# A change to a kernel

A Trainium2 kernel in raw Bass. Each change is traced through the code before it is run; then its result is given, and at the end why.

## The inputs

From the reference program:

~~~python
kernel_name = 'mk_adaln_ffn_d2_seqx_r8_70a462'
~~~

The reference program's inputs, by name, type and shape:

~~~text
x: float32 [128, 32, 256]
itok_B_1_198: int32 [128]
itok_Bx257_0_4111: int32 [128, 257]
itok_B_37_3939: int32 [128]
L0_cond_weights: float32 [200, 32, 32]
L0_ffn_gate_weight: float32 [8, 256]
L0_ffn_gate_lora_A: float32 [16, 256]
L0_ffn_gate_lora_B: float32 [8, 16]
L0_ffn_gate_up_proj: float32 [8, 256, 256]
L0_ffn_down_proj: float32 [8, 128, 256]
L0_ffn_gup_lora_A: float32 [8, 16, 256]
L0_ffn_gup_lora_B: float32 [8, 256, 16]
L0_ffn_down_lora_A: float32 [8, 16, 128]
L0_ffn_down_lora_B: float32 [8, 256, 16]
L1_cond_Wq: float32 [256, 256]
L1_cond_Wk: float32 [128, 256]
L1_cond_Wv: float32 [128, 256]
L1_cond_Wo: float32 [256, 256]
L1_cond_q_norm_scale: float32 [32]
L1_cond_k_norm_scale: float32 [32]
L1_cond_k_blocks: float32 [4112, 4, 16, 32]
L1_cond_v_blocks: float32 [4112, 4, 16, 32]
L1_ffn_w_router: float32 [2, 256]
L1_ffn_w_fc: float32 [2, 1024, 256]
L1_ffn_w_proj: float32 [2, 256, 1024]
~~~

## The kernel

This version passes the check below. Parts that the changes do not touch are left out, as marked.

~~~python
from contextlib import ExitStack
import numpy as np
import concourse.bass as bass
from concourse import mybir
from concourse.alu_op_type import AluOpType as ALU
F32 = mybir.dt.float32
I32 = mybir.dt.int32
ACT = mybir.ActivationFunctionType
AX = mybir.AxisListType
P = 128
B, T, D = 128, 32, 256
NT = B * T // P
BT = P // T
E0, I0, R0 = 8, 128, 16
E1, H1 = 2, 1024
N0 = (2 * B * T + E0 * (P - 1)) // P + 1
N1 = (B * T + E1 * (P - 1)) // P
H, G, HD = 8, 4, 32
KW = G * HD
BLK, NBLK, NPHYS = 16, 257, 4112
WIN = 128
NR = 11
NE = 3
KR = NR * BLK // 2
NK = 2 * KR
NH = H + G
QK = NH * HD
SCALE = 256.0 ** -0.5
EPS = 1e-6
BIG = 65536.0
TWO_PI = 2 * np.pi
# ... lines 32 to 34 left out
def constants():
    at, cols, n = {}, [], 0
    p = np.arange(P)
    def put(name, a):
        nonlocal n
        a = np.broadcast_to(np.asarray(a, np.float32), (P, np.shape(a)[-1]))
        at[name] = (n, n + a.shape[1])
        cols.append(a)
        n += a.shape[1]
# ... lines 44 to 56 left out
    put("pair", np.tile(np.arange(8), NR)[None, :])
# ... lines 58 to 62 left out
    def __init__(self, eng, sem):
        self.eng, self.sem, self.base, self.n = eng, sem, 0, 0
    def link(self, ins):
        self.n += 1
        ins.then_inc(self.sem, 1)
        self.eng.wait_ge(self.sem, self.base + self.n)
    def enter(self, k, per_round):
        self.start = self.base + self.n
        self.base, self.n, self.per_round = self.start + k * per_round, 0, per_round
    def leave(self, rounds):
        assert self.n == self.per_round, (self.n, self.per_round)
        self.base, self.n = self.start + rounds * self.per_round, 0
class Step:
    def __init__(self, s, r, q, n, unroll, full):
        self.s, self.r, self.q, self.n, self.unroll, self.full = s, r, q, n, unroll, full
    def has(self, off):
        return self.full or 0 <= self.s + off < self.n
    def slot(self, off=0):
        return (self.q + off) % self.unroll
    def turn(self, off=0):
        return self.r + (self.q + off) // self.unroll
def skewed(eng, n, unroll, lead, lag, chain=None, per_round=0):
    rounds = (n - lead - lag) // unroll
    for s in range(-lead, lag):
        yield Step(s, s // unroll, s % unroll, n, unroll, False)
    with eng.Fori(0, rounds) as k:
        if chain:
            chain.enter(k, per_round)
        for u in range(lag, lag + unroll):
            yield Step(k * unroll + u, k + u // unroll, u % unroll, n, unroll, True)
        if chain:
            chain.leave(rounds)
    for s in range(lag + rounds * unroll, n + lag):
        yield Step(s, s // unroll, s % unroll, n, unroll, False)
def wait(eng, sem, value):
    if isinstance(value, int):
        if value <= 0:
            return
    else:
        assert value.min_val >= 1, value.min_val
    eng.wait_ge(sem, value)
def col(ap, i, n=1):
    return ap[:, bass.ds(i, n)]
def build(nc, at, x, kv_lens, table, cond, consts, cond_w, gate_t, gate_a, gate_bt, gup, down, gup_a, gup_bt,
          down_a, down_bt, wqkv, wo, norm_scale, cache, router1, fc, proj, out):
    with ExitStack() as ctx:
        def sb(name, shape, dt=F32):
            return ctx.enter_context(nc.sbuf_tensor(name, shape, dt))
        def dram(name, shape):
            return nc.dram_tensor(name, shape, F32, kind="Internal").ap()
        def sem(name):
            return ctx.enter_context(nc.semaphore(name))
        def sems(name, n):
            return [sem(f"{name}{i}") for i in range(n)]
        bank = [ctx.enter_context(nc.psum_tensor(f"bank{i}", [P, 512], F32)) for i in range(8)]
        cw_dram = dram("cond_w_by_batch", [B * T, T])
        slots0 = dram("slots0_in", [N0 * P, D])
        slots0_out = dram("slots0_out", [N0 * P, D])
        x1_dram = dram("x1_rows", [B * T, D])
        copies = dram("written_blocks", [NE * B * BLK, 2 * KW])
# ... lines 123 to 125 left out
        rows = sb("rows", [P, NT * D])
        qt = sb("qt", [P, NT * 2 * P])
        experts = sb("experts", [P, 8192])
        kvring = sb("kvring", [KR, 8 * 4 * KW])
        work = sb("work", [P, 10240])
        wqkv_sb = sb("wqkv_sb", [P, 2 * 512])
        wo_sb = sb("wo_sb", [P, 2 * D])
# ... lines 133 to 145 left out
        guard = sb("guard", [P, 1])
        angle_i = sb("angle_i", [P, NT * 16], I32)
        entry_i = sb("entry_i", [P, NE], I32)
        dest_i = sb("dest_i", [P, NT], I32)
        read_i = sb("read_i", [KR, 2 * B], I32)
        delta = sb("delta", [P, B])
        logit0 = sb("logit0", [P, NT * E0])
        logit1 = sb("logit1", [P, NT * E1])
        route = sb("route", [P, 9 * 256])
        slot_i = sb("slot_i", [P, 3 * NT], I32)
# ... lines 156 to 159 left out
        def c(name):
            a, b = at[name]
            return cst[:, a:b]
        ident = c("ident")
# ... lines 164 to 190 left out
        os_ = [work[:, 2304 + k * 256:2560 + k * 256] for k in range(4)]
        s2_in, s2_out = sems("slot_tile_in", 4), sems("slot_tile_stored", 4)
        s2_t, s2_tc, s2_g, s2_sg, s2_a, s2_ta, s2_tac, s2_d, s2_dc = (sem("l0_" + n) for n in (
            "turned", "turned_copied", "gate_up", "silu", "hidden", "hidden_turned", "hidden_turned_copied",
            "down", "down_copied"))
# ... lines 196 to 198 left out
        qkv = [work[:, 4096 + k * 512:4608 + k * 512] for k in range(4)]
        x1t = [work[:, 6144 + k * 256:6400 + k * 256] for k in range(2)]
        sq = [work[:, 6656 + k * 384:7040 + k * 384] for k in range(2)]
        xn, xg, rc, rs = (work[:, 7424 + k * 384:7808 + k * 384] for k in range(4))
        x1a = work[:, 8960:9216]
        ms, sd, rinv = ([work[:, 9216 + k * 32 + j * 16:9228 + k * 32 + j * 16] for j in range(2)] for k in range(3))
        s3_og, s3_x, s3_st, s3_sc = sems("experts_out_in", 4), sems("x_in", 4), sems("x1_stored", 4), sems("kv_scattered", 4)
        s3_c, s3_t, s3_tc, s3_q, s3_sq, s3_v, s3_ms, s3_sd, s3_xn, s3_qk, s3_tq, s3_tqc = (sem("qkv_" + n) for n in (
            "combined", "turned", "turned_copied", "projected", "squared", "v_copied", "mean_square", "root",
            "normed", "roped", "q_turned", "q_turned_copied"))
        kv = [kvring[:, k * 512:k * 512 + 512] for k in range(8)]
        qbd = [work[:, k * 1024:k * 1024 + 1024] for k in range(2)]
        kt = [work[:, 2048 + k * 176:2224 + k * 176] for k in range(2)]
        dist = [work[:, 2400 + k * 176:2576 + k * 176] for k in range(2)]
        pen = [work[:, 2752 + k * 176:2928 + k * 176] for k in range(2)]
        sc = [work[:, 3104 + k * 352:3456 + k * 352] for k in range(2)]
        pr = [work[:, 3808 + k * 352:4160 + k * 352] for k in range(2)]
        pn = [work[:, 4512 + k * 352:4864 + k * 352] for k in range(2)]
        pt = [work[0:KR, 5216 + k * 512:5728 + k * 512] for k in range(2)]
        ot = [work[:, 6240 + k * 256:6496 + k * 256] for k in range(2)]
        mx, ng, sm, ri = ([work[:, 6752 + k * 8 + j * 4:6754 + k * 8 + j * 4] for j in range(2)] for k in range(4))
        junk = [work[:, 6784 + k * 256:7040 + k * 256] for k in range(2)]
        s4_in = sems("cache_rows_in", 8)
# ... lines 222 to 248 left out
        copies_pairs = copies.rearrange("(n r) f -> n (r f)", r=2)
        cache_blocks = cache.rearrange("(n r) f -> n (r f)", r=BLK)
        cache_pairs = cache.rearrange("(n r) f -> n (r f)", r=2)
# ... lines 252 to 258 left out
        def stage3_drained(eng):
            eng.wait_ge(s3_tq, NT)
            for k in range(4):
                eng.wait_ge(s3_st[k], 16 * NT // 4)
                eng.wait_ge(s3_sc[k], 16 * NT // 4)
        @block.sync
        def _(sp):
# ... lines 266 to 285 left out
            for st in skewed(sp, N0, 4, 3, 5):
                if st.has(3):
                    wait(sp, s2_t, st.s)
                    sp.dma_start(xs[st.slot(3)], slots0[bass.ds((st.s + 3) * P, P), :]).then_inc(s2_in[st.slot(3)], 16)
                if st.has(-1):
                    sp.wait_ge(s2_dc, st.s)
                    sp.dma_start(slots0_out[bass.ds((st.s - 1) * P, P), :], os_[st.slot(-1)]).then_inc(
                        s2_out[st.slot(-1)], 16)
# ... lines 294 to 329 left out
        def _(pool):
            def gather(dst, src, index, done, bound=None):
                kw = {} if bound is None else {"bounds_check": bound, "oob_is_err": False}
                pool.indirect_dma_start(dst, None, src, bass.IndirectOffsetOnAxis(ap=index, axis=0), **kw).then_inc(done, 16)
            def scatter(dst, src, index, done, bound=None):
                kw = {} if bound is None else {"bounds_check": bound, "oob_is_err": False}
                pool.indirect_dma_start(dst, bass.IndirectOffsetOnAxis(ap=index, axis=0), src, None, **kw).then_inc(done, 16)
# ... lines 337 to 349 left out
            for i in range(NT):
                for j in range(2):
                    scatter(slots0, rows[:, i * D:i * D + D], slot_i[:, j * NT + i:j * NT + i + 1], s_sc0)
            pool.wait_ge(s_idx, 1)
            for b in range(8):
                gather(kv[b], cache_pairs, read_i[:, b:b + 1], s4_in[b], NPHYS * 8 - 1)
            for k in range(4):
                pool.wait_ge(s2_out[k], 16 * ((N0 + 3 - k) // 4))
            for i in range(NT + 3):
                if i < NT:
# ... lines 360 to 362 left out
                if i >= 3:
                    pool.wait_ge(s3_qk, i - 2)
                    pool.wait_ge(s3_v, i - 2)
                    scatter(copies, qkv[(i - 3) % 4][:, 2 * P:512], dest_i[:, i - 3:i - 2], s3_sc[(i - 3) % 4],
                            NE * B * BLK - 1)
            for k in range(4):
                pool.wait_ge(s3_sc[k], 16 * NT // 4)
            for b in range(B + 2):
                if 8 <= b < B:
                    pool.wait_ge(s4_pv, b - 7)
                    gather(kv[b % 8], cache_pairs, read_i[:, b:b + 1], s4_in[b % 8], NPHYS * 8 - 1)
                if b >= 2:
                    c0 = b - 2
                    pool.wait_ge(s4_in[c0 % 8], 32 * (c0 // 8) + 16)
                    gather(kv[c0 % 8], copies_pairs, read_i[:, B + c0:B + c0 + 1], s4_in[c0 % 8], NE * B * 8 - 1)
            pool.wait_ge(s_slot, 2)
            pool.wait_ge(s4_wc, NT)
            for i in range(NT):
# ... lines 381 to 387 left out
        def _(act):
# ... lines 389 to 415 left out
            for st in skewed(act, N0, 4, 1, 2):
# ... lines 417 to 420 left out
                if st.has(0):
                    act.wait_ge(s2_ta, st.s + 1)
                    wait(act, s2_d, st.s - 1)
                    act.activation(hat[st.q % 2], bank[4 + st.q % 2][:, 0:P], ACT.Copy).then_inc(s2_tac, 1)
            for st in skewed(act, NT, 4, 1, 4):
                if st.has(1):
# ... lines 427 to 429 left out
                if st.has(0):
                    act.wait_ge(s3_q, st.s + 1)
                    wait(act, s3_ms, st.s - 1)
                    act.activation(sq[st.q % 2], bank[2 + st.q % 2][:, 0:QK], ACT.Square).then_inc(s3_sq, 1)
                    wait(act, s3_sc[st.q], 16 * st.turn())
                    act.activation(qkv[st.q][:, QK:512], bank[2 + st.q % 2][:, QK:512], ACT.Copy).then_inc(s3_v, 1)
                    act.wait_ge(s3_ms, st.s + 1)
                    wait(act, s3_xn, st.s - 1)
                    act.activation(sd[st.q % 2], ms[st.q % 2], ACT.Sqrt, bias=c("eps"), scale=1.0 / HD).then_inc(s3_sd, 1)
                if st.has(-1):
                    act.wait_ge(s3_tq, st.s)
                    act.activation(col(qt, (st.s - 1) * 2 * P, 2 * P), bank[4 + st.slot(-1) % 2][:, 0:2 * P],
                                   ACT.Copy).then_inc(s3_tqc, 1)
            stage3_drained(act)
            act.wait_ge(s_idx, 1)
            for st in skewed(act, B, 8, 4, 7):
                if st.q % 2 == 1 and st.has(-2):
                    tile = 2 * st.turn(-3) + st.slot(-3) // 4
                    pair = st.slot(-3) // 2 % 2
                    act.wait_ge(s4_pv, st.s - 1)
                    dst = ot[st.slot(-3) // 4].rearrange("p (h b t) -> p b h t", h=2, b=BT)
                    src = bank[6][:, :].rearrange("p (b g h t) -> p b g h t", b=2, g=G, h=2)
                    for g in range(G):
                        act.activation(dst[HD * g:HD * g + HD, 2 * pair:2 * pair + 2, :, :],
                                       src[HD * g:HD * g + HD, :, g, :, :], ACT.Copy).then_inc(s4_oc, 1)
                if st.has(3):
                    act.wait_ge(s4_kt, st.s + 4)
                    wait(act, s4_s, st.s + 2)
                    act.activation(kt[st.slot(3) % 2], bank[st.slot(3) % 2][:, 0:NK], ACT.Copy).then_inc(s4_ktc, 1)
                    wait(act, s4_pen, st.s + 2)
                    act.activation(dist[st.slot(3) % 2], c("keypos"), ACT.Abs, bias=col(delta, st.s + 3)).then_inc(s4_di, 1)
                if st.has(1):
                    act.wait_ge(s4_ng, st.s + 2)
                    wait(act, s4_pn, st.s)
                    for g in range(2):
                        act.activation(pr[st.slot(1) % 2][:, g * NK:g * NK + NK], sc[st.slot(1) % 2][:, g * NK:g * NK + NK],
                                       ACT.Exp, bias=ng[st.slot(1) % 2][:, g:g + 1], scale=SCALE,
                                       accum_out=sm[st.slot(1) % 2][:, g:g + 1]).then_inc(s4_ex, 1)
                if st.q % 4 == 2 and st.has(-6):
                    tile = 2 * st.turn(-6) + st.slot(-6) // 4
                    act.wait_ge(s4_w, tile + 1)
                    act.activation(col(rows, tile * D, D), bank[7][:, 0:D], ACT.Copy).then_inc(s4_wc, 1)
            act.wait_ge(s_m, 2)
# ... lines 473 to 488 left out
        def _(pe):
# ... lines 490 to 525 left out
            def ranks(onehot, n, turn):
                pe.wait_ge(s_oh, turn)
                pe.matmul(bank[6][:, 0:n], c("before"), onehot, start=True, stop=True)
                pe.matmul(bank[7][:, 0:n], c("ones"), onehot, start=True, stop=True).then_inc(s_rank, 1)
# ... lines 530 to 540 left out
            for st in skewed(pe, N0, 4, 2, 3):
# ... lines 542 to 562 left out
                if st.has(0):
                    q = st.q % 2
                    pe.wait_ge(s2_a, st.s + 1)
                    pe.transpose(bank[4 + q][:, 0:P], ha[q], ident).then_inc(s2_ta, 1)
            for st in skewed(pe, NT, 4, 1, 4):
                if st.has(1):
# ... lines 569 to 573 left out
                if st.has(0):
                    q = st.q % 2
                    pe.wait_ge(s3_tc, st.s + 1)
                    wait(pe, s3_xn, st.s - 1)
                    for h in range(2):
                        mm = pe.matmul(bank[2 + q][:, :], x1t[q][:, h * P:h * P + P], wqkv_sb[:, h * 512:h * 512 + 512],
                                       start=(h == 0), stop=(h == 1))
                    mm.then_inc(s3_q, 1)
                if st.has(-1):
                    q = st.slot(-1)
                    pe.wait_ge(s3_qk, st.s)
                    wait(pe, s3_tqc, st.s - 2)
                    for h in range(2):
                        mm = pe.transpose(bank[4 + q % 2][:, h * P:h * P + P], qkv[q][:, h * P:h * P + P], ident)
                    mm.then_inc(s3_tq, 1)
            for st in skewed(pe, B, 8, 4, 7):
                if st.has(3):
                    q = st.slot(3)
                    pe.wait_ge(s4_in[q], 32 * st.turn(3) + 32)
                    if not st.full and st.s < -1:
                        pe.wait_ge(s3_tqc, NT)
                    for r in range(2):
                        mm = pe.transpose(bank[q % 2][:, r * KR:r * KR + KR], kv[q][:, r * 256:r * 256 + KW], ident[0:KR, 0:KR])
                    mm.then_inc(s4_kt, 1)
                if st.has(2):
                    q, tile = st.slot(2), 2 * st.turn(2) + st.slot(2) // 4
                    pe.wait_ge(s4_ktc, st.s + 3)
                    pe.wait_ge(s4_qbd, G * (tile + 1))
                    wait(pe, s4_ng, st.s + 1)
                    for g in range(2):
                        mm = pe.matmul(bank[2 + q % 2][:, g * NK:g * NK + NK],
                                       qbd[q // 4][:, (q % 4) * 256 + g * P:(q % 4) * 256 + g * P + P], kt[q % 2],
                                       start=True, stop=True)
                    mm.then_inc(s4_s, 1)
                if st.has(-1):
                    q = st.slot(-1)
                    pe.wait_ge(s4_tpc, st.s)
                    if q % 2 == 0:
                        wait(pe, s4_oc, 2 * (st.s - 1))
                    for r in range(2):
                        mm = pe.matmul(bank[6][:, (q % 2) * 256:(q % 2) * 256 + 256], kv[q][:, r * 256 + KW:r * 256 + 2 * KW],
                                       pt[q % 2][:, r * 256:r * 256 + 256], start=(r == 0), stop=(r == 1))
                    mm.then_inc(s4_pv, 1)
                if st.has(0):
                    q = st.q
                    pe.wait_ge(s4_pn, st.s + 1)
                    for r in range(2):
                        for g in range(2):
                            mm = pe.transpose(bank[4 + q % 2][0:KR, (2 * r + g) * P:(2 * r + g) * P + P],
                                              pn[q % 2][:, g * NK + r * KR:g * NK + r * KR + KR], ident)
                    mm.then_inc(s4_tp, 1)
                if st.q % 4 == 2 and st.has(-6):
                    tile, t = 2 * st.turn(-6) + st.slot(-6) // 4, st.slot(-6) // 4
                    pe.wait_ge(s4_oc, 2 * G * (tile + 1))
                    wait(pe, s4_wc, tile)
                    for h in range(2):
                        mm = pe.matmul(bank[7][:, 0:D], ot[t][:, h * P:h * P + P], wo_sb[:, h * D:h * D + D],
                                       start=(h == 0), stop=(h == 1))
                    mm.then_inc(s4_w, 1)
# ... lines 633 to 669 left out
        def _(dve):
# ... lines 671 to 776 left out
            link(dve.tensor_copy(angle_i[:], turns))
            link(dve.tensor_copy(turns, angle_i[:]))
# ... lines 779 to 799 left out
            def by_expert(ap, n):
                return ap.rearrange("p (i e) -> p i e", e=n)
            def spread(ap, n):
                return ap[:, :, None].broadcast_to([P, NT, n])
# ... lines 804 to 808 left out
            def best(logits, onehot, top):
                link(dve.tensor_reduce(top, by_expert(logits, E0), AX.X, ALU.max))
                link(dve.tensor_tensor(by_expert(b_eq, E0), by_expert(logits, E0), spread(top, E0), ALU.is_equal))
                link(dve.tensor_tensor(by_expert(b_eq, E0), by_expert(b_eq, E0), rev, ALU.mult))
                link(dve.tensor_reduce(b_small[:, 96:128], by_expert(b_eq, E0), AX.X, ALU.max))
                link(dve.tensor_tensor(by_expert(onehot, E0), rev, spread(b_small[:, 96:128], E0), ALU.is_equal))
# ... lines 815 to 842 left out
            def pick(onehot, n, dst):
                link(dve.tensor_tensor(b_prod[:, 0:NT * n], onehot, b_slot[:, 0:NT * n], ALU.mult))
                link(dve.tensor_reduce(b_small[:, 64:96], by_expert(b_prod[:, 0:NT * n], n), AX.X, ALU.add))
                return dve.tensor_copy(dst, b_small[:, 64:96])
# ... lines 847 to 878 left out
            for st in skewed(dve, NT, 4, 2, 4, ch, 24):
# ... lines 880 to 890 left out
                if st.has(0):
                    q = st.q % 2
                    dve.wait_ge(s3_sq, st.s + 1)
                    dve.tensor_reduce(ms[q], sq[q].rearrange("p (h d) -> p h d", h=NH), AX.X, ALU.add).then_inc(s3_ms, 1)
                    dve.wait_ge(s3_sd, st.s + 1)
                    dve.wait_ge(s3_v, st.s + 1)
                    link(dve.reciprocal(rinv[q], sd[q]))
                    heads = lambda ap: ap.rearrange("p (h d) -> p h d", h=NH)
                    dve.tensor_tensor(heads(xn), heads(bank[2 + q][:, 0:QK]), rinv[q][:, :, None].broadcast_to([P, NH, HD]),
                                      ALU.mult).then_inc(s3_xn, 1)
                    dve.wait_ge(s3_xn, st.s + 1)
                    link(dve.tensor_tensor(xg, xn, nscale[:], ALU.mult))
                    hv = lambda ap: ap.rearrange("p (h f) -> p h f", f=16)
                    for dst, tab in ((rc, cosine), (rs, sine)):
                        link(dve.tensor_tensor(hv(dst), hv(xg), col(tab, st.s * 16, 16)[:, None, :].broadcast_to([P, 2 * NH, 16]),
                                               ALU.mult))
                    wait(dve, s3_tq, st.s - 3)
                    wait(dve, s3_sc[st.q], 16 * st.turn())
                    lo, hi = (lambda ap: ap.rearrange("p (h w f) -> p h w f", h=NH, w=2)[:, :, 0, :],
                              lambda ap: ap.rearrange("p (h w f) -> p h w f", h=NH, w=2)[:, :, 1, :])
                    o = qkv[st.q][:, 0:QK]
                    link(dve.tensor_tensor(lo(o), lo(rc), hi(rs), ALU.subtract))
                    dve.tensor_tensor(hi(o), hi(rc), lo(rs), ALU.add).then_inc(s3_qk, 1)
            stage3_drained(dve)
            link(dve.memset(work[:, 0:2048], 0.0))
            dve.wait_ge(s3_tqc, NT)
            for st in skewed(dve, B, 8, 4, 7, ch, 10):
                if st.q % 4 == 0 and st.has(4):
                    tile, t = 2 * st.turn(4) + st.slot(4) // 4, st.slot(4) // 4
                    wait(dve, s4_s, st.s)
                    for g in range(G):
                        p0 = HD * g
                        src = qt[p0:p0 + HD, bass.ds(tile * 2 * P, 2 * P)].rearrange("p (h b t) -> p b h t", h=2, b=BT)
                        dst = qbd[t][p0:p0 + HD, :].rearrange("p (b g h t) -> p b g h t", b=BT, g=G, h=2)[:, :, g, :, :]
                        dve.tensor_copy(dst, src).then_inc(s4_qbd, 1)
                if st.has(2):
                    q = st.slot(2) % 2
                    dve.wait_ge(s4_di, st.s + 3)
                    dve.tensor_scalar(pen[q], dist[q], WIN / 2, -1e30, ALU.is_gt, ALU.mult).then_inc(s4_pen, 1)
                    wait(dve, s4_ex, 2 * (st.s + 1))
                    dve.wait_ge(s4_s, st.s + 3)
                    dve.wait_ge(s4_pen, st.s + 3)
                    dve.memset(guard[:], 0.0)
                    for g in range(2):
                        dve.tensor_tensor_reduce(sc[q][:, g * NK:g * NK + NK], bank[2 + q][:, g * NK:g * NK + NK], pen[q],
                                                 1.0, -3e38, ALU.add, ALU.max, mx[q][:, g:g + 1]).then_inc(s4_ttr, 1)
                    dve.wait_ge(s4_ttr, 2 * (st.s + 3))
                    dve.tensor_scalar(ng[q], mx[q], -SCALE, None, ALU.mult).then_inc(s4_ng, 1)
                if st.has(1):
                    q = st.slot(1) % 2
                    dve.wait_ge(s4_ex, 2 * (st.s + 2))
                    link(dve.reciprocal(ri[q], sm[q]))
                    wait(dve, s4_tp, st.s)
# ... lines 944 to 947 left out
                if st.has(0):
                    q = st.q % 2
                    dve.wait_ge(s4_tp, st.s + 1)
                    wait(dve, s4_pv, st.s - 1)
                    dve.tensor_copy(pt[q], bank[4 + q][0:KR, :]).then_inc(s4_tpc, 1)
                if st.q % 4 == 3 and st.has(-7):
                    tile = 2 * st.turn(-7) + st.slot(-7) // 4
# ... lines 955 to 997 left out
def kernel(**inputs):
# ... lines 999 to 1001 left out
    def halves(w):
        return w.reshape(-1, P, w.shape[-1]).transpose(1, 0, 2).reshape(P, -1)
# ... lines 1004 to 1035 left out
    args = [nc.dram_tensor(f"in_{k}", v.shape, mybir.dt.from_np(v.dtype), kind="ExternalInput").ap()
            for k, v in arrays.items()]
    out = nc.dram_tensor("out_x", (B * T, D), F32, kind="ExternalOutput").ap()
# ... lines 1039 to 1041 left out
def norm_rows(q_scale, k_scale):
    row = np.concatenate([np.tile(q_scale, H), np.tile(k_scale, G)])
    return np.broadcast_to(row[None, :], (P, QK))
~~~

## The check

Each version is built for the chip and then run in the instruction-level simulator with its race detector on. The run must end, and the outputs must be finite and agree with the reference within bounds. A version can fail by a data race, a semaphore race, a deadlock, NaN or inf, wrong values, a read of memory that it has not written, or a refusal by the build. The simulator fills memory that was never written with NaN and refuses most reads of bytes that still belong to an earlier tile. The race detector takes semaphore waits and drains, with what follows from them, as order. Queue order serves between TensorE's matmuls and transposes, except in the row-tile case below; on another engine it does not order a compute instruction's write after an earlier compute instruction's read, whatever the distance. It also counts as data races, when nothing orders them, two engines on one PSUM bank and 32-partition quadrant, reads included; two matmuls from different row tiles of one tiling mode into one bank and quadrant; and two Pool instructions in which different Q7 cores both read or both write the same 16 partitions, the cores being counted from each operand's start partition. A wait on an engine's compute instruction covers its earlier compute instructions. Most reads of SBUF or PSUM bytes last written under another tensor's name are refused, padding included.

## Change 1, to the kernel above

~~~diff
--- before.py
+++ after.py
@@ -23,6 +23,8 @@
 NE = 3
 KR = NR * BLK // 2
 NK = 2 * KR
+RING = 16
+AHEAD = 12
 NH = H + G
 QK = NH * HD
 SCALE = 256.0 ** -0.5
@@ -126,7 +128,7 @@
         rows = sb("rows", [P, NT * D])
         qt = sb("qt", [P, NT * 2 * P])
         experts = sb("experts", [P, 8192])
-        kvring = sb("kvring", [KR, 8 * 4 * KW])
+        kvring = sb("kvring", [KR, RING * 4 * KW])
         work = sb("work", [P, 10240])
         wqkv_sb = sb("wqkv_sb", [P, 2 * 512])
         wo_sb = sb("wo_sb", [P, 2 * D])
@@ -144,7 +146,6 @@
         small = sb("small", [P, 96])
         index_work = sb("index_work", [P, 640])
         guard = sb("guard", [P, 1])
-        angle_i = sb("angle_i", [P, NT * 16], I32)
         entry_i = sb("entry_i", [P, NE], I32)
         dest_i = sb("dest_i", [P, NT], I32)
         read_i = sb("read_i", [KR, 2 * B], I32)
@@ -152,6 +153,7 @@
         logit0 = sb("logit0", [P, NT * E0])
         logit1 = sb("logit1", [P, NT * E1])
         route = sb("route", [P, 9 * 256])
+        angle_i = route[:, 1024:1536].bitcast(I32)
         slot_i = sb("slot_i", [P, 3 * NT], I32)
         weight = sb("weight", [P, 3 * NT])
         tile_expert = sb("tile_expert", [P, 80])
@@ -206,7 +208,8 @@
         s3_c, s3_t, s3_tc, s3_q, s3_sq, s3_v, s3_ms, s3_sd, s3_xn, s3_qk, s3_tq, s3_tqc = (sem("qkv_" + n) for n in (
             "combined", "turned", "turned_copied", "projected", "squared", "v_copied", "mean_square", "root",
             "normed", "roped", "q_turned", "q_turned_copied"))
-        kv = [kvring[:, k * 512:k * 512 + 512] for k in range(8)]
+        pbank = [bank[2], bank[3], bank[6], bank[7]]
+        kv = [kvring[:, k * 512:k * 512 + 512] for k in range(RING)]
         qbd = [work[:, k * 1024:k * 1024 + 1024] for k in range(2)]
         kt = [work[:, 2048 + k * 176:2224 + k * 176] for k in range(2)]
         dist = [work[:, 2400 + k * 176:2576 + k * 176] for k in range(2)]
@@ -218,7 +221,7 @@
         ot = [work[:, 6240 + k * 256:6496 + k * 256] for k in range(2)]
         mx, ng, sm, ri = ([work[:, 6752 + k * 8 + j * 4:6754 + k * 8 + j * 4] for j in range(2)] for k in range(4))
         junk = [work[:, 6784 + k * 256:7040 + k * 256] for k in range(2)]
-        s4_in = sems("cache_rows_in", 8)
+        s4_in = sems("cache_rows_in", RING)
         (s4_z, s4_qbd, s4_kt, s4_ktc, s4_s, s4_di, s4_pen, s4_ttr, s4_ng, s4_ex, s4_ri, s4_pn, s4_tp, s4_tpc, s4_pv,
          s4_oc, s4_w, s4_wc, s4_lg) = (sem("att_" + n) for n in (
              "q_zeroed", "q_spread", "k_turned", "k_turned_copied", "scores", "distance", "penalty", "masked",
@@ -287,10 +290,10 @@
                 if st.has(3):
                     wait(sp, s2_t, st.s)
                     sp.dma_start(xs[st.slot(3)], slots0[bass.ds((st.s + 3) * P, P), :]).then_inc(s2_in[st.slot(3)], 16)
-                if st.has(-1):
-                    sp.wait_ge(s2_dc, st.s)
-                    sp.dma_start(slots0_out[bass.ds((st.s - 1) * P, P), :], os_[st.slot(-1)]).then_inc(
-                        s2_out[st.slot(-1)], 16)
+                if st.has(-3):
+                    sp.wait_ge(s2_dc, st.s - 2)
+                    sp.dma_start(slots0_out[bass.ds((st.s - 3) * P, P), :], os_[st.slot(-3)]).then_inc(
+                        s2_out[st.slot(-3)], 16)
             sp.wait_ge(s2_d, N0)
             sp.dma_start(fc_v, fc).then_inc(s_exp1, 16)
             sp.dma_start(proj_v, proj).then_inc(s_exp1, 16)
@@ -351,30 +354,29 @@
                 for j in range(2):
                     scatter(slots0, rows[:, i * D:i * D + D], slot_i[:, j * NT + i:j * NT + i + 1], s_sc0)
             pool.wait_ge(s_idx, 1)
-            for b in range(8):
+            for b in range(RING):
                 gather(kv[b], cache_pairs, read_i[:, b:b + 1], s4_in[b], NPHYS * 8 - 1)
             for k in range(4):
                 pool.wait_ge(s2_out[k], 16 * ((N0 + 3 - k) // 4))
-            for i in range(NT + 3):
+            for i in range(NT + 4):
                 if i < NT:
                     wait(pool, s3_c, i - 3)
                     for j in range(2):
                         gather(og[i % 4][j], slots0_out, slot_i[:, j * NT + i:j * NT + i + 1], s3_og[i % 4])
-                if i >= 3:
-                    pool.wait_ge(s3_qk, i - 2)
-                    pool.wait_ge(s3_v, i - 2)
-                    scatter(copies, qkv[(i - 3) % 4][:, 2 * P:512], dest_i[:, i - 3:i - 2], s3_sc[(i - 3) % 4],
+                if i >= 4:
+                    pool.wait_ge(s3_qk, i - 3)
+                    pool.wait_ge(s3_v, i - 3)
+                    scatter(copies, qkv[i % 4][:, 2 * P:512], dest_i[:, i - 4:i - 3], s3_sc[i % 4],
                             NE * B * BLK - 1)
             for k in range(4):
                 pool.wait_ge(s3_sc[k], 16 * NT // 4)
-            for b in range(B + 2):
-                if 8 <= b < B:
-                    pool.wait_ge(s4_pv, b - 7)
-                    gather(kv[b % 8], cache_pairs, read_i[:, b:b + 1], s4_in[b % 8], NPHYS * 8 - 1)
-                if b >= 2:
-                    c0 = b - 2
-                    pool.wait_ge(s4_in[c0 % 8], 32 * (c0 // 8) + 16)
-                    gather(kv[c0 % 8], copies_pairs, read_i[:, B + c0:B + c0 + 1], s4_in[c0 % 8], NE * B * 8 - 1)
+            for b in range(RING - AHEAD, B + RING - AHEAD):
+                if RING <= b < B:
+                    pool.wait_ge(s4_pv, b - RING + 1)
+                    gather(kv[b % RING], cache_pairs, read_i[:, b:b + 1], s4_in[b % RING], NPHYS * 8 - 1)
+                c0 = b - (RING - AHEAD)
+                pool.wait_ge(s4_in[c0 % RING], 32 * (c0 // RING) + 16)
+                gather(kv[c0 % RING], copies_pairs, read_i[:, B + c0:B + c0 + 1], s4_in[c0 % RING], NE * B * 8 - 1)
             pool.wait_ge(s_slot, 2)
             pool.wait_ge(s4_wc, NT)
             for i in range(NT):
@@ -422,7 +424,7 @@
                     act.wait_ge(s2_ta, st.s + 1)
                     wait(act, s2_d, st.s - 1)
                     act.activation(hat[st.q % 2], bank[4 + st.q % 2][:, 0:P], ACT.Copy).then_inc(s2_tac, 1)
-            for st in skewed(act, NT, 4, 1, 4):
+            for st in skewed(act, NT, 4, 1, 5):
                 if st.has(1):
                     act.wait_ge(s3_t, st.s + 2)
                     wait(act, s3_q, st.s)
@@ -430,45 +432,56 @@
                 if st.has(0):
                     act.wait_ge(s3_q, st.s + 1)
                     wait(act, s3_ms, st.s - 1)
-                    act.activation(sq[st.q % 2], bank[2 + st.q % 2][:, 0:QK], ACT.Square).then_inc(s3_sq, 1)
+                    act.activation(sq[st.q % 2], pbank[st.q][:, 0:QK], ACT.Square).then_inc(s3_sq, 1)
                     wait(act, s3_sc[st.q], 16 * st.turn())
-                    act.activation(qkv[st.q][:, QK:512], bank[2 + st.q % 2][:, QK:512], ACT.Copy).then_inc(s3_v, 1)
+                    act.activation(qkv[st.q][:, QK:512], pbank[st.q][:, QK:512], ACT.Copy).then_inc(s3_v, 1)
+                if st.has(-2):
+                    act.wait_ge(s3_tq, st.s - 1)
+                    act.activation(col(qt, (st.s - 2) * 2 * P, 2 * P), bank[4 + st.slot(-2) % 2][:, 0:2 * P],
+                                   ACT.Copy).then_inc(s3_tqc, 1)
+                if st.has(0):
                     act.wait_ge(s3_ms, st.s + 1)
                     wait(act, s3_xn, st.s - 1)
                     act.activation(sd[st.q % 2], ms[st.q % 2], ACT.Sqrt, bias=c("eps"), scale=1.0 / HD).then_inc(s3_sd, 1)
-                if st.has(-1):
-                    act.wait_ge(s3_tq, st.s)
-                    act.activation(col(qt, (st.s - 1) * 2 * P, 2 * P), bank[4 + st.slot(-1) % 2][:, 0:2 * P],
-                                   ACT.Copy).then_inc(s3_tqc, 1)
             stage3_drained(act)
             act.wait_ge(s_idx, 1)
-            for st in skewed(act, B, 8, 4, 7):
-                if st.q % 2 == 1 and st.has(-2):
-                    tile = 2 * st.turn(-3) + st.slot(-3) // 4
-                    pair = st.slot(-3) // 2 % 2
-                    act.wait_ge(s4_pv, st.s - 1)
-                    dst = ot[st.slot(-3) // 4].rearrange("p (h b t) -> p b h t", h=2, b=BT)
-                    src = bank[6][:, :].rearrange("p (b g h t) -> p b g h t", b=2, g=G, h=2)
+            act.wait_ge(s4_z, 1)
+            act.wait_ge(s3_tqc, NT)
+            for st in skewed(act, B, 8, 4, 9):
+                if st.has(-1):
+                    q = st.slot(-1) % 2
+                    act.wait_ge(s4_ng, st.s)
+                    wait(act, s4_pn, st.s - 2)
+                    for g in range(2):
+                        act.activation(pr[q][:, g * NK:g * NK + NK], sc[q][:, g * NK:g * NK + NK], ACT.Exp,
+                                       bias=ng[q][:, g:g + 1], scale=SCALE, accum_out=sm[q][:, g:g + 1]).then_inc(s4_ex, 1)
+                if st.has(2):
+                    q = st.slot(2) % 2
+                    act.wait_ge(s4_kt, st.s + 3)
+                    wait(act, s4_s, st.s + 1)
+                    act.activation(kt[q], bank[q][:, 0:NK], ACT.Copy).then_inc(s4_ktc, 1)
+                    wait(act, s4_pen, st.s + 1)
+                    act.activation(dist[q], c("keypos"), ACT.Abs, bias=col(delta, st.s + 2)).then_inc(s4_di, 1)
+                if st.q % 4 == 0 and st.has(4):
+                    tile, t = 2 * st.turn(4) + st.slot(4) // 4, st.slot(4) // 4
+                    wait(act, s4_s, st.s)
+                    for g in range(G):
+                        p0 = HD * g
+                        src = qt[p0:p0 + HD, bass.ds(tile * 2 * P, 2 * P)].rearrange("p (h b t) -> p b h t", h=2, b=BT)
+                        dst = qbd[t][p0:p0 + HD, :].rearrange("p (b g h t) -> p b g h t", b=BT, g=G, h=2)[:, :, g, :, :]
+                        act.activation(dst, src, ACT.Copy).then_inc(s4_qbd, 1)
+                if st.q % 2 == 1 and st.has(-6):
+                    pair = st.slot(-7) // 2 % 2
+                    act.wait_ge(s4_pv, st.s - 5)
+                    dst = ot[st.slot(-7) // 4].rearrange("p (h b t) -> p b h t", h=2, b=BT)
+                    src = bank[6 + pair][:, :].rearrange("p (b g h t) -> p b g h t", b=2, g=G, h=2)
                     for g in range(G):
                         act.activation(dst[HD * g:HD * g + HD, 2 * pair:2 * pair + 2, :, :],
                                        src[HD * g:HD * g + HD, :, g, :, :], ACT.Copy).then_inc(s4_oc, 1)
-                if st.has(3):
-                    act.wait_ge(s4_kt, st.s + 4)
-                    wait(act, s4_s, st.s + 2)
-                    act.activation(kt[st.slot(3) % 2], bank[st.slot(3) % 2][:, 0:NK], ACT.Copy).then_inc(s4_ktc, 1)
-                    wait(act, s4_pen, st.s + 2)
-                    act.activation(dist[st.slot(3) % 2], c("keypos"), ACT.Abs, bias=col(delta, st.s + 3)).then_inc(s4_di, 1)
-                if st.has(1):
-                    act.wait_ge(s4_ng, st.s + 2)
-                    wait(act, s4_pn, st.s)
-                    for g in range(2):
-                        act.activation(pr[st.slot(1) % 2][:, g * NK:g * NK + NK], sc[st.slot(1) % 2][:, g * NK:g * NK + NK],
-                                       ACT.Exp, bias=ng[st.slot(1) % 2][:, g:g + 1], scale=SCALE,
-                                       accum_out=sm[st.slot(1) % 2][:, g:g + 1]).then_inc(s4_ex, 1)
-                if st.q % 4 == 2 and st.has(-6):
-                    tile = 2 * st.turn(-6) + st.slot(-6) // 4
+                if st.q % 4 == 3 and st.has(-8):
+                    tile = 2 * st.turn(-8) + st.slot(-8) // 4
                     act.wait_ge(s4_w, tile + 1)
-                    act.activation(col(rows, tile * D, D), bank[7][:, 0:D], ACT.Copy).then_inc(s4_wc, 1)
+                    act.activation(col(rows, tile * D, D), bank[1][:, D:2 * D], ACT.Copy).then_inc(s4_wc, 1)
             act.wait_ge(s_m, 2)
             act.activation(weight[:, 2 * NT:3 * NT], weight[:, 2 * NT:3 * NT], ACT.Exp).then_inc(s_me, 1)
             for st in skewed(act, 2 * N1, 4, 3, 2):
@@ -564,7 +577,7 @@
                     q = st.q % 2
                     pe.wait_ge(s2_a, st.s + 1)
                     pe.transpose(bank[4 + q][:, 0:P], ha[q], ident).then_inc(s2_ta, 1)
-            for st in skewed(pe, NT, 4, 1, 4):
+            for st in skewed(pe, NT, 4, 1, 5):
                 if st.has(1):
                     q = st.slot(1)
                     pe.wait_ge(s3_c, st.s + 2)
@@ -574,62 +587,69 @@
                 if st.has(0):
                     q = st.q % 2
                     pe.wait_ge(s3_tc, st.s + 1)
-                    wait(pe, s3_xn, st.s - 1)
+                    wait(pe, s3_xn, st.s - 3)
                     for h in range(2):
-                        mm = pe.matmul(bank[2 + q][:, :], x1t[q][:, h * P:h * P + P], wqkv_sb[:, h * 512:h * 512 + 512],
+                        mm = pe.matmul(pbank[st.q][:, :], x1t[q][:, h * P:h * P + P], wqkv_sb[:, h * 512:h * 512 + 512],
                                        start=(h == 0), stop=(h == 1))
                     mm.then_inc(s3_q, 1)
-                if st.has(-1):
-                    q = st.slot(-1)
-                    pe.wait_ge(s3_qk, st.s)
-                    wait(pe, s3_tqc, st.s - 2)
+                if st.has(-2):
+                    q = st.slot(-2)
+                    pe.wait_ge(s3_qk, st.s - 1)
+                    wait(pe, s3_tqc, st.s - 3)
                     for h in range(2):
                         mm = pe.transpose(bank[4 + q % 2][:, h * P:h * P + P], qkv[q][:, h * P:h * P + P], ident)
                     mm.then_inc(s3_tq, 1)
-            for st in skewed(pe, B, 8, 4, 7):
+            for st in skewed(pe, B, RING, 4, 11):
+                if st.has(-5):
+                    q = st.slot(-5)
+                    pe.wait_ge(s4_tpc, st.s - 4)
+                    if q % 2 == 0:
+                        wait(pe, s4_oc, 2 * (st.s - 7))
+                    for r in range(2):
+                        mm = pe.matmul(bank[6 + q // 2 % 2][:, (q % 2) * 256:(q % 2) * 256 + 256],
+                                       kv[q][:, r * 256 + KW:r * 256 + 2 * KW], pt[q % 2][:, r * 256:r * 256 + 256],
+                                       start=(r == 0), stop=(r == 1))
+                    mm.then_inc(s4_pv, 1)
+                if st.has(-3):
+                    q = st.slot(-3)
+                    pe.wait_ge(s4_pn, st.s - 2)
+                    wait(pe, s4_tpc, st.s - 4)
+                    for r in range(2):
+                        for g in range(2):
+                            mm = pe.transpose(bank[4 + q % 2][0:KR, (2 * r + g) * P:(2 * r + g) * P + P],
+                                              pn[q % 2][:, g * NK + r * KR:g * NK + r * KR + KR], ident)
+                    mm.then_inc(s4_tp, 1)
+                if st.has(1):
+                    q, tile = st.slot(1), 4 * st.turn(1) + st.slot(1) // 4
+                    pe.wait_ge(s4_ktc, st.s + 2)
+                    pe.wait_ge(s4_qbd, G * (tile + 1))
+                    wait(pe, s4_ng, st.s)
+                    for g in range(2):
+                        mm = pe.matmul(bank[2 + q % 2][:, g * NK:g * NK + NK],
+                                       qbd[q // 4 % 2][:, (q % 4) * 256 + g * P:(q % 4) * 256 + g * P + P], kt[q % 2],
+                                       start=True, stop=True)
+                    mm.then_inc(s4_s, 1)
+                if st.q % 4 == 2 and st.has(-7):
+                    tile, t = 4 * st.turn(-7) + st.slot(-7) // 4, st.slot(-7) // 4 % 2
+                    pe.wait_ge(s4_oc, 2 * G * (tile + 1))
+                    if not st.full:
+                        wait(pe, s4_ktc, min(st.s + 2, B))
+                    wait(pe, s4_wc, tile)
+                    for h in range(2):
+                        mm = pe.matmul(bank[1][:, D:2 * D], ot[t][:, h * P:h * P + P], wo_sb[:, h * D:h * D + D],
+                                       start=(h == 0), stop=(h == 1))
+                    mm.then_inc(s4_w, 1)
                 if st.has(3):
                     q = st.slot(3)
                     pe.wait_ge(s4_in[q], 32 * st.turn(3) + 32)
                     if not st.full and st.s < -1:
                         pe.wait_ge(s3_tqc, NT)
+                    wait(pe, s4_ktc, st.s + 2)
+                    if st.q % 4 == 0 and st.has(-9):
+                        pe.wait_ge(s4_wc, 4 * st.turn(-9) + st.slot(-9) // 4 + 1)
                     for r in range(2):
                         mm = pe.transpose(bank[q % 2][:, r * KR:r * KR + KR], kv[q][:, r * 256:r * 256 + KW], ident[0:KR, 0:KR])
                     mm.then_inc(s4_kt, 1)
-                if st.has(2):
-                    q, tile = st.slot(2), 2 * st.turn(2) + st.slot(2) // 4
-                    pe.wait_ge(s4_ktc, st.s + 3)
-                    pe.wait_ge(s4_qbd, G * (tile + 1))
-                    wait(pe, s4_ng, st.s + 1)
-                    for g in range(2):
-                        mm = pe.matmul(bank[2 + q % 2][:, g * NK:g * NK + NK],
-                                       qbd[q // 4][:, (q % 4) * 256 + g * P:(q % 4) * 256 + g * P + P], kt[q % 2],
-                                       start=True, stop=True)
-                    mm.then_inc(s4_s, 1)
-                if st.has(-1):
-                    q = st.slot(-1)
-                    pe.wait_ge(s4_tpc, st.s)
-                    if q % 2 == 0:
-                        wait(pe, s4_oc, 2 * (st.s - 1))
-                    for r in range(2):
-                        mm = pe.matmul(bank[6][:, (q % 2) * 256:(q % 2) * 256 + 256], kv[q][:, r * 256 + KW:r * 256 + 2 * KW],
-                                       pt[q % 2][:, r * 256:r * 256 + 256], start=(r == 0), stop=(r == 1))
-                    mm.then_inc(s4_pv, 1)
-                if st.has(0):
-                    q = st.q
-                    pe.wait_ge(s4_pn, st.s + 1)
-                    for r in range(2):
-                        for g in range(2):
-                            mm = pe.transpose(bank[4 + q % 2][0:KR, (2 * r + g) * P:(2 * r + g) * P + P],
-                                              pn[q % 2][:, g * NK + r * KR:g * NK + r * KR + KR], ident)
-                    mm.then_inc(s4_tp, 1)
-                if st.q % 4 == 2 and st.has(-6):
-                    tile, t = 2 * st.turn(-6) + st.slot(-6) // 4, st.slot(-6) // 4
-                    pe.wait_ge(s4_oc, 2 * G * (tile + 1))
-                    wait(pe, s4_wc, tile)
-                    for h in range(2):
-                        mm = pe.matmul(bank[7][:, 0:D], ot[t][:, h * P:h * P + P], wo_sb[:, h * D:h * D + D],
-                                       start=(h == 0), stop=(h == 1))
-                    mm.then_inc(s4_w, 1)
             ranks(onehot1, NT * E1, 2)
             pe.wait_ge(s_exp1, 32)
             pe.wait_ge(s_slot, 2)
@@ -774,8 +794,8 @@
             link(dve.tensor_tensor(ang.rearrange("p (i f) -> p i f", f=16), tokpos[:, :, None].broadcast_to([P, NT, 16]),
                                    c("freq")[:, None, :].broadcast_to([P, NT, 16]), ALU.mult))
             link(dve.tensor_scalar(turns, ang, 1.0 / TWO_PI, None, ALU.mult))
-            link(dve.tensor_copy(angle_i[:], turns))
-            link(dve.tensor_copy(turns, angle_i[:]))
+            link(dve.tensor_copy(angle_i, turns))
+            link(dve.tensor_copy(turns, angle_i))
             for part in (C1, C2, C3):
                 link(dve.scalar_tensor_tensor(out=ang, in0=turns, scalar=-part, in1=ang, op0=ALU.mult, op1=ALU.add))
             link(dve.tensor_scalar(cosine[:], ang, float(np.pi / 2), None, ALU.add))
@@ -876,7 +896,7 @@
                     dve.tensor_copy(os_[q], bank[6 + q % 2][:, 0:D]).then_inc(s2_dc, 1)
             dve.wait_ge(s_w, 16 * 7)
             link(dve.tensor_scalar(nscale[:], nscale[:], 1.0, None, ALU.add))
-            for st in skewed(dve, NT, 4, 2, 4, ch, 24):
+            for st in skewed(dve, NT, 4, 2, 5, ch, 16):
                 if st.has(2):
                     q, tile = st.slot(2), st.s + 2
                     dve.wait_ge(s3_og[q], 32 * st.turn(2) + 32)
@@ -891,67 +911,69 @@
                 if st.has(0):
                     q = st.q % 2
                     dve.wait_ge(s3_sq, st.s + 1)
+                    wait(dve, s3_sd, st.s - 1)
                     dve.tensor_reduce(ms[q], sq[q].rearrange("p (h d) -> p h d", h=NH), AX.X, ALU.add).then_inc(s3_ms, 1)
-                    dve.wait_ge(s3_sd, st.s + 1)
-                    dve.wait_ge(s3_v, st.s + 1)
+                if st.has(-1):
+                    q, q4 = st.slot(-1) % 2, st.slot(-1)
+                    dve.wait_ge(s3_sd, st.s)
+                    dve.wait_ge(s3_v, st.s)
                     link(dve.reciprocal(rinv[q], sd[q]))
                     heads = lambda ap: ap.rearrange("p (h d) -> p h d", h=NH)
-                    dve.tensor_tensor(heads(xn), heads(bank[2 + q][:, 0:QK]), rinv[q][:, :, None].broadcast_to([P, NH, HD]),
+                    dve.tensor_tensor(heads(xn), heads(pbank[q4][:, 0:QK]), rinv[q][:, :, None].broadcast_to([P, NH, HD]),
                                       ALU.mult).then_inc(s3_xn, 1)
-                    dve.wait_ge(s3_xn, st.s + 1)
+                    dve.wait_ge(s3_xn, st.s)
                     link(dve.tensor_tensor(xg, xn, nscale[:], ALU.mult))
                     hv = lambda ap: ap.rearrange("p (h f) -> p h f", f=16)
                     for dst, tab in ((rc, cosine), (rs, sine)):
-                        link(dve.tensor_tensor(hv(dst), hv(xg), col(tab, st.s * 16, 16)[:, None, :].broadcast_to([P, 2 * NH, 16]),
-                                               ALU.mult))
-                    wait(dve, s3_tq, st.s - 3)
-                    wait(dve, s3_sc[st.q], 16 * st.turn())
+                        ins = dve.tensor_tensor(hv(dst), hv(xg), col(tab, (st.s - 1) * 16, 16)[:, None, :].broadcast_to(
+                            [P, 2 * NH, 16]), ALU.mult)
+                    link(ins)
+                    wait(dve, s3_tq, st.s - 4)
+                    wait(dve, s3_sc[q4], 16 * st.turn(-1))
                     lo, hi = (lambda ap: ap.rearrange("p (h w f) -> p h w f", h=NH, w=2)[:, :, 0, :],
                               lambda ap: ap.rearrange("p (h w f) -> p h w f", h=NH, w=2)[:, :, 1, :])
-                    o = qkv[st.q][:, 0:QK]
-                    link(dve.tensor_tensor(lo(o), lo(rc), hi(rs), ALU.subtract))
+                    o = qkv[q4][:, 0:QK]
+                    dve.tensor_tensor(lo(o), lo(rc), hi(rs), ALU.subtract)
                     dve.tensor_tensor(hi(o), hi(rc), lo(rs), ALU.add).then_inc(s3_qk, 1)
             stage3_drained(dve)
-            link(dve.memset(work[:, 0:2048], 0.0))
-            dve.wait_ge(s3_tqc, NT)
-            for st in skewed(dve, B, 8, 4, 7, ch, 10):
-                if st.q % 4 == 0 and st.has(4):
-                    tile, t = 2 * st.turn(4) + st.slot(4) // 4, st.slot(4) // 4
-                    wait(dve, s4_s, st.s)
-                    for g in range(G):
-                        p0 = HD * g
-                        src = qt[p0:p0 + HD, bass.ds(tile * 2 * P, 2 * P)].rearrange("p (h b t) -> p b h t", h=2, b=BT)
-                        dst = qbd[t][p0:p0 + HD, :].rearrange("p (b g h t) -> p b g h t", b=BT, g=G, h=2)[:, :, g, :, :]
-                        dve.tensor_copy(dst, src).then_inc(s4_qbd, 1)
-                if st.has(2):
-                    q = st.slot(2) % 2
-                    dve.wait_ge(s4_di, st.s + 3)
-                    dve.tensor_scalar(pen[q], dist[q], WIN / 2, -1e30, ALU.is_gt, ALU.mult).then_inc(s4_pen, 1)
-                    wait(dve, s4_ex, 2 * (st.s + 1))
-                    dve.wait_ge(s4_s, st.s + 3)
-                    dve.wait_ge(s4_pen, st.s + 3)
-                    dve.memset(guard[:], 0.0)
-                    for g in range(2):
-                        dve.tensor_tensor_reduce(sc[q][:, g * NK:g * NK + NK], bank[2 + q][:, g * NK:g * NK + NK], pen[q],
-                                                 1.0, -3e38, ALU.add, ALU.max, mx[q][:, g:g + 1]).then_inc(s4_ttr, 1)
-                    dve.wait_ge(s4_ttr, 2 * (st.s + 3))
-                    dve.tensor_scalar(ng[q], mx[q], -SCALE, None, ALU.mult).then_inc(s4_ng, 1)
-                if st.has(1):
-                    q = st.slot(1) % 2
-                    dve.wait_ge(s4_ex, 2 * (st.s + 2))
-                    link(dve.reciprocal(ri[q], sm[q]))
-                    wait(dve, s4_tp, st.s)
+            dve.memset(work[:, 0:2048], 0.0).then_inc(s4_z, 1)
+            for st in skewed(dve, B, 8, 4, 9, ch, 2):
+                if st.has(-2):
+                    q = st.q % 2
+                    dve.wait_ge(s4_ex, 2 * (st.s - 1))
+                    wait(dve, s4_tp, st.s - 3)
+                    dve.reciprocal(ri[q], sm[q]).then_inc(s4_ri, 1)
+                if st.has(-4):
+                    q = st.q % 2
+                    dve.wait_ge(s4_tp, st.s - 3)
+                    wait(dve, s4_pv, st.s - 5)
+                    dve.tensor_copy(pt[q], bank[4 + q][0:KR, :]).then_inc(s4_tpc, 1)
+                if st.has(-2):
+                    q = st.q % 2
+                    dve.wait_ge(s4_ri, st.s - 1)
                     for g in range(2):
                         ins = dve.tensor_scalar(pn[q][:, g * NK:g * NK + NK], pr[q][:, g * NK:g * NK + NK], ri[q][:, g:g + 1],
                                                 None, ALU.mult)
                     ins.then_inc(s4_pn, 1)
                 if st.has(0):
                     q = st.q % 2
-                    dve.wait_ge(s4_tp, st.s + 1)
-                    wait(dve, s4_pv, st.s - 1)
-                    dve.tensor_copy(pt[q], bank[4 + q][0:KR, :]).then_inc(s4_tpc, 1)
-                if st.q % 4 == 3 and st.has(-7):
-                    tile = 2 * st.turn(-7) + st.slot(-7) // 4
+                    wait(dve, s4_ex, 2 * (st.s - 1))
+                    dve.wait_ge(s4_s, st.s + 1)
+                    dve.wait_ge(s4_pen, st.s + 1)
+                    dve.memset(guard[:], 0.0)
+                    for g in range(2):
+                        dve.tensor_tensor_reduce(sc[q][:, g * NK:g * NK + NK], bank[2 + q][:, g * NK:g * NK + NK], pen[q],
+                                                 1.0, -3e38, ALU.add, ALU.max, mx[q][:, g:g + 1]).then_inc(s4_ttr, 1)
+                if st.has(1):
+                    q = st.slot(1) % 2
+                    dve.wait_ge(s4_di, st.s + 2)
+                    dve.tensor_scalar(pen[q], dist[q], WIN / 2, -1e30, ALU.is_gt, ALU.mult).then_inc(s4_pen, 1)
+                if st.has(0):
+                    q = st.q % 2
+                    dve.wait_ge(s4_ttr, 2 * (st.s + 1))
+                    dve.tensor_scalar(ng[q], mx[q], -SCALE, None, ALU.mult).then_inc(s4_ng, 1)
+                if st.q % 4 == 0 and st.has(-9):
+                    tile = 2 * st.turn(-9) + st.slot(-9) // 4
                     dve.wait_ge(s4_wc, tile + 1)
                     for e in range(E1):
                         ins = dve.scalar_tensor_tensor(out=junk[e], in0=col(rows, tile * D, D), scalar=1.0,
~~~

### Trace

1. Hunks in order.
- `RING = 16`, `AHEAD = 12`; `kvring` doubles to 32 KiB per partition.
- `angle_i` becomes `route[:, 1024:1536]` as I32.
- `pbank` = banks 2, 3, 6, 7; `kv` and `s4_in` get 16 entries.
- SP: the `slots0_out` store moves to offset −3.
- Pool: 16 prefetches, scatter lag 4, `copies` gather lag 4.
- ACT stage 3: `pbank`, `qt` copy at −2. Stage 4: reordered, takes the `qbd` copies, reads banks 6/7 and `bank[1][:, D:2*D]`.
- PE stage 3: `pbank`, new waits. Stage 4: unroll 16, lag 11, output matmul into bank 1.
- DVE: `angle_i` calls; stage 3 split, two links dropped, count 16; stage 4 reordered, `s4_z`, `s4_ri`, count 2.

2. Builder asserts. The old stage-3 count 24 is 6 links a step: five printed, one in left-out lines. Now three printed plus one, times 4, is 16. The old stage-4 count 10 is 8 reciprocals plus 2; the reciprocal link goes, leaving 2. `wait` minima in loops: DVE `s3_tq, st.s - 4` at s=5 is 1; `16 * st.turn(-1)` is 16(k+1); PE `s4_wc, tile` at s=14 is 1. Tails: PE runs 7 rounds (11..122), then to 138; the last output matmul is s=134. ACT's last copy is s=135 and DVE's last logit step s=136, both below 137. SBUF grows a net 14 KiB; several allocations are left out, so the total cannot be formed.

3. `angle_i`. It is written by a linked copy before its read, under the name `route`. The other users of those columns are left out.

4. SP. The store of tile t waits `s2_dc` t+1, at step t+3, behind a load waiting `s2_t` t+3 (tile t+2 turned). PE leads by 2 and reaches that near step t. DVE's reuse wait on `os_` is left out; slot and semaphore indices still match.

5. Stage 3 banks. PE writes `pbank[s%4]` after `s3_xn` s−3, meaning tile s−4 was normed. That DVE read came after `dve.wait_ge(s3_v, st.s)`, which covers both ACT reads and also keeps ACT and DVE apart on the bank. Are banks 6/7 free at tile 2? PE waits `s3_c`; DVE combined after `s3_og`; Pool gathered after all `s2_out`; those stores waited `s2_dc`, DVE's reads of banks 6/7. The chain closes. Banks 4/5: tile t waits `s3_tqc` t−1, the copy of t−2.

6. Stage 3 SBUF. `ms` of tile s waits `s3_sd` s−1 (Sqrt of s−2). `sd` waits `s3_xn` s−1. `link(ins)` on the `rs` product covers the `rc` product and both `xg` reads. Can `rc` of tile t overwrite what the unlinked `lo`/`hi` ops of t−1 read? `link(dve.reciprocal(...))` of tile t is a later DVE instruction and is waited on first, so it covers them. `lo(o)` and `hi(o)` are disjoint 16-column halves; `s3_qk` on the second covers the first. `qkv[q4]` for tile 4 (s=5) waits `s3_tq` 1 and `s3_sc[0]` 16. The scatter at i=4 uses `qkv[0]`, column 0, after `s3_qk` 1; i=35 serves tile 31.

7. Stage 3 progress. ACT step s needs `s3_tq` of tile s−2 (PE step s, needing DVE step s−1) and the scatter of s−4 (Pool i=s). DVE step s needs `og` s+2, behind the scatter of s−3, roped at DVE step s−2. The Square of tile s precedes ACT's `s3_tq` wait. No cycle among printed waits.

8. `kv` ring. b=4: c0=0 waits `s4_in[0]` 16. b=16: waits `s4_pv` 1, refills slot 0. b=20: c0=16 waits 48. b=131: c0=127. PE waits `32*turn+32` with unroll 16, matching. Batch s+3 needs Pool at b=s+7, which needs PV of s−9, done at PE step s−4.

9. Bank 1, the shared one. Take tile 0: PE s=10 writes columns 256:512. ACT's copy of `kt` for batch 11 read bank 1 earlier; `pe.wait_ge(s4_ktc, st.s + 2)` = 12 covers it. In the same step PE transposes batch 13 into bank 1. Can ACT's `rows` copy, which waits only `s4_w` 1, overlap it? That copy is at ACT step 11, after `act.wait_ge(s4_kt, st.s + 3)` = 14 in the same step, so batch 13's transposes are complete. The next PE write to bank 1 is batch 15 at s=12, behind `s4_wc` (3//4)+1 = 1 and `s4_ktc` 14. The next output matmul, s=14, waits `s4_wc` 1 and `s4_ktc` 16. Tail: s=122 transposes batch 125, ACT step 123 waits 126; s=124 waits `s4_wc` 29 (tile 28); s=130 and 134 wait `s4_ktc` 128. The two-matmul group is contiguous, so no `start` falls inside it. All operands start at partition 0, so no second row tile appears.

10. Banks 6/7. Batch b goes to bank 6+(b//2)%2. For b=4 (s=9) the wait is `s4_oc` 4, pair 0 copied. ACT step 7 copies pair 0 after `s4_pv` 2; step 9 reads bank 7 after `s4_pv` 4. `ot` for tile T is first written at ACT step 4T+7; step 4T+3 waited `s4_w` T−1, the read by tile T−2. First use follows `s3_qk` 32 and `s3_tqc` 32 on PE. `ranks` afterwards waits `s_oh`, raised in left-out DVE lines after the loop that waits `s4_wc` 32.

11. `qbd`. The memset reaches ACT by `s4_z`, and `qt` by `s3_tqc` NT. Tile T is written at step 4T−4 after `s4_s` 4T−4, the last batch of T−2. Slot `slot(4)//4` under unroll 8 and `q // 4 % 2` under unroll 16 both give T mod 2.

12. Double buffers, each needing batch b−2 finished. `kt`: `s4_s` s+1 for b=s+2. `dist`: `s4_pen` s+1. `pen` for s+1: its reader of s−1 was waited by `s4_ttr` one step before. `sc`, `mx`, `ng`: `s4_ex` 2(s−1), which follows `s4_ng`. `pr`, `sm`: `s4_pn` s−2, itself after `s4_ri`. `ri`, `pn`: `s4_tp` s−3. `pt`: `s4_pv` s−5. Banks 4/5: `s4_tpc` s−4. Banks 2/3: `s4_ng` s. Every count fits.

13. Stage 4 progress. Each wait at step s on PE, ACT or DVE is met by step s−1 or earlier of another engine: for example PE's `s4_tpc` s−4 is DVE step s−1, and PE's `s4_oc` 8(T+1) at 4T+10 is ACT step 4T+9.

14. No printed line shows a fault. The riskiest new access is ACT's read of `bank[1][:, D:2 * D]` between K transposes, closed by `act.wait_ge(s4_kt, st.s + 3)` before it and the `s4_wc` wait at `st.q % 4 == 0` after it. What stays open is SBUF space and the `route` overlap, both in left-out lines. The forecast is a pass.

Verdict before the run: it passes the check (chance of passing: 70 in 100).

### Result

The version passed the check.

## Why change 1 passed

A near version failed with a data race:

~~~text
PsumBankConflict: PSUM bank conflict (core 0): Activation READ(bank1) and the earlier PE WRITE(bank1) both use PSUM bank 1, partitions 0-31, and nothing orders them: the earlier instruction is PE instruction #924 and engine Activation is only synchronized with PE instructions through #922.
Prior Instruction I-4598 :  PE Matmult out=[dt.float32@bank1_set+256:[[512, 128], [1, 256]]] in=[dt.float32@wo_sb_set+256:[[512, 128], [1, 256]], dt.float32@work_set+6368:[[10240, 128], [1, 128]]] start_tensor_calc=False stop_tensor_calc=True tile_size=(128, 128) tile_position=(0, 0)  update:S[att_projected]++1
[cut]
~~~

From that version to this one:

~~~diff
--- before.py
+++ after.py
@@ -630,4 +630,14 @@
                                        start=True, stop=True)
                     mm.then_inc(s4_s, 1)
+                if st.q % 4 == 2 and st.has(-7):
+                    tile, t = 4 * st.turn(-7) + st.slot(-7) // 4, st.slot(-7) // 4 % 2
+                    pe.wait_ge(s4_oc, 2 * G * (tile + 1))
+                    if not st.full:
+                        wait(pe, s4_ktc, min(st.s + 2, B))
+                    wait(pe, s4_wc, tile)
+                    for h in range(2):
+                        mm = pe.matmul(bank[1][:, D:2 * D], ot[t][:, h * P:h * P + P], wo_sb[:, h * D:h * D + D],
+                                       start=(h == 0), stop=(h == 1))
+                    mm.then_inc(s4_w, 1)
                 if st.has(3):
                     q = st.slot(3)
@@ -641,14 +651,4 @@
                         mm = pe.transpose(bank[q % 2][:, r * KR:r * KR + KR], kv[q][:, r * 256:r * 256 + KW], ident[0:KR, 0:KR])
                     mm.then_inc(s4_kt, 1)
-                if st.q % 4 == 2 and st.has(-7):
-                    tile, t = 4 * st.turn(-7) + st.slot(-7) // 4, st.slot(-7) // 4 % 2
-                    pe.wait_ge(s4_oc, 2 * G * (tile + 1))
-                    if not st.full:
-                        wait(pe, s4_ktc, min(st.s + 2, B))
-                    wait(pe, s4_wc, tile)
-                    for h in range(2):
-                        mm = pe.matmul(bank[1][:, D:2 * D], ot[t][:, h * P:h * P + P], wo_sb[:, h * D:h * D + D],
-                                       start=(h == 0), stop=(h == 1))
-                    mm.then_inc(s4_w, 1)
             ranks(onehot1, NT * E1, 2)
             pe.wait_ge(s_exp1, 32)
~~~

The weak spot is bank 1, which now holds two things: the K transposes of odd batches in columns 0:176 and the output projection in `bank[1][:, D:2 * D]`. The earlier kernel kept the projection in `bank[7]`.

At PE step 10 both land in bank 1: tile 0's projection and batch 13's transposes. At ACT step 11, `act.activation(kt[q], bank[q][:, 0:NK], ACT.Copy)` reads the bank after `act.wait_ge(s4_kt, st.s + 3)`, which is 14; no `s4_w` wait precedes it in that step.

In this version the projection block stands before `if st.has(3):`, so `mm.then_inc(s4_kt, 1)` comes after both projection matmuls and the wait covers them. In the near version the block follows the transposes. The message fits: ACT is synchronized through #922, while #924, the last projection matmul, is two instructions later. The reader is cut from the message; it is likely the `kt` copy, since the `rows` copy waits on `s4_w`, which #924 itself raises.

The rule comes from the Trainium skill, "PSUM — Partial Sum Buffer": two engines on one bank and quadrant collide even at disjoint columns, and matmuls complete in program order. The message agrees with it. A chip run: not run.

The trace in hindsight. The forecast was right. Step 13's "each wait" is too wide: DVE's waits on its own `s4_ri` and `s4_ttr` are met by DVE itself in the same step.

Step 9 found the shared bank but left out the deciding pair. It closed the `kt` copy of batch 11 against the projection, and the `rows` copy against batch 13's transposes. It did not test the `kt` copy of batch 13 against the projection of step 10, which is safe because the projection is issued before the transposes that raise `s4_kt` to 14. Step 14 therefore named a neighbouring access as the riskiest.

Steps 2, 3, 4 and 10 rested on left-out lines. The pass settles, for the build and simulator, SBUF space, the link counts 16 and 2, and the `route` overlap.

To carry over. When a matmul output moves into a PSUM bank that another engine already reads, list every reader of that bank, whatever its columns. For each one, check that the increment it waits on, directly or through another engine, is on the new matmul or on a matmul, transpose or explicit drain issued after it in the PE queue, or that the matmul waits for the read, directly or through another engine.
